# A change to a kernel

A Trainium2 kernel in Tile for eight cores. Each change is traced through the code before it is run; then its result is given, and at the end why.

## The inputs

From the reference program:

~~~python
kernel_name = 'mk_adaln_ffn_d1_seqx_r4_5d9366'
~~~

The reference program's inputs, by name, type and shape, before any split over the cores:

~~~text
x: bfloat16 [8, 256, 256]
cond_256: bfloat16 [8, 64]
L0_cond_q_right: bfloat16 [4, 64]
L0_cond_spectral_gate: bfloat16 [1, 1, 1, 64]
L0_ffn_router_w: bfloat16 [256, 8]
L0_ffn_router_b: bfloat16 [8]
L0_ffn_w1: bfloat16 [8, 256, 2048]
L0_ffn_b1: bfloat16 [8, 2048]
L0_ffn_w2: bfloat16 [8, 1024, 256]
L0_ffn_b2: bfloat16 [8, 256]
~~~

## The kernel

This version passes the check below.

~~~python
import ml_dtypes
import numpy as np
import concourse.bass as bass
import concourse.tile as tile
from concourse import mybir
BF = mybir.dt.bfloat16
F16 = mybir.dt.float16
F32 = mybir.dt.float32
I32 = mybir.dt.int32
ALU = mybir.AluOpType
ACTF = mybir.ActivationFunctionType
AX = mybir.AxisListType
CAPS = (48, 64)
SERVED = 32
GROUPS = [list(range(8))]
CORES = ("core_a", "core_b", "hbm")
def input_shard_spec():
    return {
        "x": (CORES, None, None),
    }
def _quaternion_table():
    left = [[(0, 1), (1, -1), (2, -1), (3, -1)],
            [(1, 1), (0, 1), (3, -1), (2, 1)],
            [(2, 1), (3, 1), (0, 1), (1, -1)],
            [(3, 1), (2, -1), (1, 1), (0, 1)]]
    right = [[(0, 1), (1, -1), (2, -1), (3, -1)],
             [(1, 1), (0, 1), (3, 1), (2, -1)],
             [(2, 1), (3, -1), (0, 1), (1, 1)],
             [(3, 1), (2, 1), (1, -1), (0, 1)]]
    conj = [1, -1, -1, -1]
    t = np.zeros((13, 2, 37), np.float32)
    for jj in range(2):
        for i in range(4):
            for a in range(4):
                q, s = left[i][a]
                t[q, jj, i * 4 + a] = s
        for jt in range(2):
            for a in range(4):
                q, s = right[a][2 * jt + jj]
                t[8 + q, jj, 16 + jt * 4 + a] = s * conj[q]
        t[12, jj, 24] = 1
        for r in range(8):
            t[r, jj, 25 + r] = 1
        for r in range(4):
            t[8 + r, jj, 33 + r] = 1
    return t.reshape(13, 74).astype(ml_dtypes.bfloat16)
def _serve_overflow(tc, ins, sb, ps, xr, oh, pos, over, rev, ones, ident, res):
    nc = tc.nc
    w1, b1, w2, b2 = (ins["L0_ffn_" + n] for n in ("w1", "b1", "w2", "b2"))
    w1v = w1.rearrange("e (k p) f -> p e k f", p=128)
    n_ = SERVED
    loose = dict(channel_multiplier=0, allow_small_or_imprecise_dtypes=True)
    lim = sb.tile([128, 2, 8], F32, name="o_lim")
    for t in range(2):
        nc.gpsimd.iota(lim[:, t, :], [[256, 8]], base=CAPS[t], **loose)
    slot = sb.tile([128, n_], F32, name="o_slot")
    nc.gpsimd.iota(slot[:], [[1, n_]], base=0, **loose)
    steps = sb.tile([1, 8, 8], F32, name="o_steps")
    nc.gpsimd.iota(steps[:], [[0, 8], [n_, 8]], base=0, **loose)
    base = sb.tile([1, 8], F32, name="o_base")
    nc.gpsimd.iota(base[:], [[256, 8]], base=CAPS[0], **loose)
    for t in range(2):
        nc.vector.scalar_tensor_tensor(lim[:, t, :], lim[:, t, :], pos[:, t:t + 1], oh[:, t, :],
                                       op0=ALU.is_le, op1=ALU.mult)
    beyond = sb.tile([128, 2], F32, name="o_beyond")
    nc.vector.reduce_max(beyond[:], lim[:], axis=AX.X)
    posx = sb.tile([128, 2], F32, name="o_posx")
    nc.vector.scalar_tensor_tensor(posx[:], pos[:], 1.0, beyond[:], op0=ALU.add, op1=ALU.mult)
    nc.vector.tensor_scalar_add(posx[:], posx[:], -1.0)
    ov = sb.tile([1, 8], F32, name="o_ov")
    nc.vector.tensor_tensor(ov[:], over[:, 0, :], over[:, 1, :], op=ALU.max)
    rem = sb.tile([1, 8], F32, name="o_rem")
    nc.vector.tensor_scalar_add(rem[:], over[:, 1, :], float(CAPS[1] - CAPS[0]))
    nc.vector.scalar_tensor_tensor(rem[:], ov[:], 0.0, rem[:], op0=ALU.is_gt, op1=ALU.mult)
    nc.vector.tensor_tensor(steps[:], rem[:].unsqueeze(2).to_broadcast([1, 8, 8]), steps[:], op=ALU.is_gt)
    n_steps = sb.tile([1, 1], F32, name="o_n")
    nc.vector.reduce_sum(n_steps[:], steps[:].rearrange("p e i -> p (e i)"), axis=AX.X)
    n_int = sb.tile([1, 1], I32, name="o_ni")
    nc.vector.tensor_copy(n_int[:], n_steps[:])
    top = sb.tile([1, 1], F32, name="o_top")
    hit = sb.tile([1, 8], F32, name="o_hit")
    mine = sb.tile([1, 8], F32, name="o_mine")
    eid = sb.tile([1, 1], I32, name="o_eid")
    off = sb.tile([1, 8], F32, name="o_off8")
    offb = sb.tile([1, 1], BF, name="o_offb")
    offs = sb.tile([128, 1], F32, name="o_off")
    posd = sb.tile([128, 2], F32, name="o_posd")
    go = sb.tile([128, 2, n_], BF, name="o_g")
    got = sb.tile([n_, 2, 128], BF, name="o_gt")
    xg = sb.tile([128, 2, n_], BF, name="o_xg")
    a1 = [sb.tile([128, 2, 512], BF, name=f"o_w1{i}") for i in range(4)]
    a2 = sb.tile([128, 8, 256], BF, name="o_w2")
    c1 = sb.tile([16, 128], BF, name="o_b1r")
    c2 = sb.tile([1, 256], BF, name="o_b2r")
    bias = sb.tile([128, 16], F32, name="o_b1")
    sig = sb.tile([128, 8, n_], BF, name="o_sg")
    h = sb.tile([128, 8, n_], BF, name="o_h")
    ysb = sb.tile([n_, 256], BF, name="o_y")
    count = nc.values_load(n_int[0:1, 0:1], min_val=0, max_val=64)
    with tc.For_i(0, count) as _:
        nc.vector.reduce_max(top[:], rem[:], axis=AX.X)
        nc.vector.scalar_tensor_tensor(hit[:], rem[:], top[:], rev[0:1, 0, :], op0=ALU.is_ge, op1=ALU.mult)
        nc.vector.reduce_max(top[:], hit[:], axis=AX.X)
        nc.vector.tensor_scalar(eid[:], top[:], -1.0, 8.0, op0=ALU.mult, op1=ALU.add)
        nc.vector.tensor_scalar(mine[:], rev[0:1, 0, :], top[:], None, op0=ALU.is_equal)
        nc.vector.tensor_tensor(off[:], mine[:], base[:], op=ALU.mult)
        nc.vector.reduce_max(offb[:], off[:], axis=AX.X)
        nc.vector.scalar_tensor_tensor(rem[:], mine[:], float(-n_), rem[:], op0=ALU.mult, op1=ALU.add)
        nc.vector.scalar_tensor_tensor(base[:], mine[:], float(n_), base[:], op0=ALU.mult, op1=ALU.add)
        e = nc.values_load(eid[0:1, 0:1], engines=[mybir.EngineType.SP], min_val=0, max_val=7)
        for q in range(2):
            for i in (1, 0):
                f0 = i * 1024 + q * 512
                nc.sync.dma_start(a1[2 * q + i][:], w1v[:, bass.ds(e, 1), :, f0:f0 + 512])
            if q == 0:
                nc.sync.dma_start(c1[:], b1[bass.ds(e, 1), :].rearrange("o (j p) -> (o j) p", p=128))
                nc.sync.dma_start(c2[:], b2[bass.ds(e, 1), :])
        nc.sync.dma_start(a2[:], w2[bass.ds(e, 1), :, :].rearrange("o (j p) d -> p (o j) d", p=128))
        op_ = ps.tile([128, 1], F32, tag="b", name="o_op")
        nc.tensor.matmul(op_[:], ones[0:1, 0:128], offb[:], start=True, stop=True)
        nc.vector.tensor_copy(offs[:], op_[:])
        nc.vector.tensor_scalar(posd[:], posx[:], offs[:], None, op0=ALU.subtract)
        for t in range(2):
            nc.vector.tensor_scalar(go[:, t, :], slot[:], posd[:, t:t + 1], None, op0=ALU.is_equal)
        xp = ps.tile([128, 2, n_], F32, tag="b", name="o_xp")
        for d in range(2):
            for t in range(2):
                nc.tensor.matmul(xp[:, d, :], xr[:, t, d * 128:(d + 1) * 128], go[:, t, :],
                                 start=(d == 0 and t == 0), stop=(d == 1 and t == 1))
        nc.vector.tensor_copy(xg[:], xp[:])
        gp = ps.tile([n_, 2, 128], BF, tag="b", name="o_gp")
        for t in range(2):
            nc.tensor.transpose(gp[:, t, :], go[:, t, :], ident[:])
        nc.scalar.copy(got[:], gp[:])
        bp = ps.tile([128, 16], F32, tag="b", name="o_bp")
        nc.tensor.matmul(bp[:], c1[:], ident[0:16, 0:16], start=True, stop=True)
        nc.vector.tensor_copy(bias[:], bp[:])
        for q in range(2):
            hp = ps.tile([128, 4, 2, n_], F32, tag="b", name="o_hp")
            for j in range(4):
                for i in (1, 0):
                    for d in range(2):
                        nc.tensor.matmul(hp[:, j, i, :], a1[2 * q + i][:, d, j * 128:(j + 1) * 128],
                                         xg[:, d, :], start=(j == 0 and i == 1 and d == 0),
                                         stop=(j == 3 and i == 0 and d == 1))
            for j in range(4):
                k = 4 * q + j
                nc.scalar.activation(sig[:, k, :], hp[:, j, 1, :], ACTF.Sigmoid, bias=bias[:, 8 + k:9 + k])
            for j in range(4):
                k = 4 * q + j
                nc.vector.scalar_tensor_tensor(h[:, k, :], hp[:, j, 0, :], bias[:, k:k + 1], sig[:, k, :],
                                               op0=ALU.add, op1=ALU.mult)
        yp = ps.tile([n_, 256], F32, tag="b", name="o_yp")
        nc.tensor.matmul(yp[:], ones[0:1, 0:n_], c2[:], start=True, stop=False)
        for j in range(8):
            nc.tensor.matmul(yp[:], h[:, j, :], a2[:, j, :], start=False, stop=(j == 7))
        nc.scalar.copy(ysb[:], yp[:])
        rp = ps.tile([128, 2, 256], F32, tag="b", name="o_rp")
        for t in range(2):
            nc.tensor.matmul(rp[:, t, :], got[:, t, :], ysb[:], start=(t == 0), stop=(t == 1))
        nc.vector.tensor_tensor(res[:], rp[:], res[:], op=ALU.add)
def kernel(tc, ins, outs):
    nc = tc.nc
    ins = {k: v[tuple(slice(None) for _ in v.shape)] for k, v in ins.items()}
    x, out = ins["x"], outs[0][:, :, :]
    cond, qr, gate = ins["cond_256"], ins["L0_cond_q_right"], ins["L0_cond_spectral_gate"]
    rw, rb = ins["L0_ffn_router_w"], ins["L0_ffn_router_b"]
    w1, b1, w2, b2 = (ins["L0_ffn_" + n] for n in ("w1", "b1", "w2", "b2"))
    pid = nc.sync.partition_id()
    table = nc.inline_tensor(_quaternion_table(), name="quat_table")
    with (
        tc.sbuf_pool(name="sb", bufs=1) as sb,
        tc.sbuf_pool(name="hp", bufs=4) as hp,
        tc.psum_pool(name="ps", bufs=4) as ps,
        tc.psum_pool(name="psy", bufs=1) as psy,
        tc.manual_schedule(),
    ):
        gs = sb.tile([13, 64], BF, name="gs")
        nc.gpsimd.dma_start(gs[12:13, :], gate.rearrange("a b c d -> (a b c) d"))
        rwt = sb.tile([128, 4, 8], BF, name="rwt")
        rwv = rw.rearrange("(i c) e -> c i e", c=64)
        nc.gpsimd.dma_start(rwt[64:128], rwv)
        st = sb.tile([13, 2, 37], BF, name="st")
        nc.scalar.dma_start(st[:], table[:, :].rearrange("r (j c) -> r j c", j=2))
        nc.sync.dma_start(gs[0:8, :], cond[:, :])
        nc.sync.dma_start(gs[8:12, :], qr[:, :])
        xn = sb.tile([128, 2, 256], BF, name="xn")
        nc.scalar.dma_start(xn[:], x[0].rearrange("(p two) d -> p two d", two=2))
        nc.sync.dma_start(rwt[0:64], rwv)
        rbt = sb.tile([1, 8], BF, name="rbt")
        nc.sync.dma_start(rbt[:], rb.unsqueeze(0))
        nc.scalar.preload_act_table(ACTF.Sigmoid)
        w1t = sb.tile([128, 2, 2048], BF, name="w1t")
        w1v = w1.rearrange("e (k p) f -> p e k f", p=128)
        for k in range(2):
            nc.sync.dma_start(w1t[:, k, :], w1v[:, bass.ds(pid, 1), k, :])
        b1r = sb.tile([16, 128], BF, name="b1r")
        nc.sync.dma_start(b1r[:], b1[bass.ds(pid, 1), :].rearrange("o (j p) -> (o j) p", p=128))
        b2r = sb.tile([1, 256], BF, name="b2r")
        nc.sync.dma_start(b2r[:], b2[bass.ds(pid, 1), :])
        w2t = sb.tile([128, 8, 256], BF, name="w2t")
        nc.sync.dma_start(w2t[:], w2[bass.ds(pid, 1), :, :].rearrange("o (j p) d -> p (o j) d", p=128))
        ident = sb.tile([128, 128], BF, name="ident")
        nc.gpsimd.memset(ident[:], 1.0)
        nc.gpsimd.affine_select(
            out=ident[:], in_=ident[:], compare_op=ALU.is_equal, fill=0.0, base=0,
            pattern=[[1, 128]], channel_multiplier=-1,
        )
        tri = sb.tile([128, 128], BF, name="tri")
        nc.gpsimd.memset(tri[:], 1.0)
        nc.gpsimd.affine_select(
            out=tri[:], in_=tri[:], compare_op=ALU.is_gt, fill=0.0, base=0,
            pattern=[[1, 128]], channel_multiplier=-1,
        )
        rev = sb.tile([128, 2, 8], F32, name="rev")
        nc.gpsimd.iota(rev[:], [[0, 2], [-1, 8]], base=8, channel_multiplier=0,
                       allow_small_or_imprecise_dtypes=True)
        erow = sb.tile([1, 2, 8], BF, name="erow")
        nc.gpsimd.iota(erow[:], [[0, 2], [256, 8]], base=0, channel_multiplier=0,
                       allow_small_or_imprecise_dtypes=True)
        wtab = sb.tile([128, 512], F16, name="wtab")
        nc.gpsimd.iota(wtab[:], [[16, 4], [256, 8], [1, 16]], base=0, channel_multiplier=0,
                       allow_small_or_imprecise_dtypes=True)
        res = sb.tile([128, 2, 256], F32, name="res")
        ones = sb.tile([128, 512], BF, name="ones")
        nc.vector.memset(ones[:], 1.0)
        caps = sb.tile([1, 2, 8], F32, name="caps")
        nc.vector.memset(caps[:, 0, :], float(CAPS[0]))
        nc.vector.memset(caps[:, 1, :], float(CAPS[1]))
        half = sb.tile([128, 2], F32, name="half")
        nc.vector.memset(half[:], -0.5)
        i2 = sb.tile([128, 64], BF, name="i2")
        nc.vector.tensor_add(i2[:], ident[:, 0:64], ident[:, 64:128])
        yb = [psy.tile([128, 512], F32, name=f"yb{i}") for i in range(4)]
        def keep_warm(n, cols=512):
            for _ in range(n):
                nc.tensor.matmul(yb[3][:, 0:cols], ones[:, 0:128], ones[:, 0:cols], start=True, stop=True)
        keep_warm(4)
        keep_warm(1, 256)
        qp = ps.tile([128, 37], F32, tag="b", name="qp")
        nc.tensor.matmul(qp[0:64, :], gs[:], st[:, 0, :], start=True, stop=True)
        nc.tensor.matmul(qp[64:128, :], gs[:], st[:, 1, :], start=True, stop=True)
        keep_warm(1)
        keep_warm(1, 384)
        xt = sb.tile([128, 2, 2, 128], BF, name="xt")
        xtp = ps.tile([128, 2, 2, 128], BF, tag="b", name="xtp")
        for t in range(2):
            for d in range(2):
                nc.tensor.transpose(xtp[:, d, t, :], xn[:, t, d * 128:(d + 1) * 128], ident[:])
        q = sb.tile([128, 37], F32, name="q")
        nc.vector.tensor_copy(q[:], qp[:])
        sq = sb.tile([128, 12], F32, name="sq")
        nrm = sb.tile([128, 2], F32, name="nrm")
        for i, (a, b) in enumerate(((25, 33), (33, 37))):
            nc.vector.tensor_tensor_reduce(sq[:, a - 25:b - 25], q[:, a:b], q[:, a:b], 1.0, 1e-8,
                                           ALU.mult, ALU.add, nrm[:, i:i + 1])
        rs = sb.tile([128, 2], F32, name="rs")
        nc.gpsimd.tensor_tensor(rs[:], nrm[:], half[:], op=ALU.pow)
        pm = sb.tile([128, 2, 4, 4], F32, name="pm")
        nc.vector.tensor_tensor(
            pm[:],
            q[:, 0:16].rearrange("p (i a) -> p i a", i=4).unsqueeze(1).to_broadcast([128, 2, 4, 4]),
            q[:, 16:24].rearrange("p (t a) -> p t a", t=2).unsqueeze(2).to_broadcast([128, 2, 4, 4]),
            op=ALU.mult,
        )
        m = sb.tile([128, 2, 4], F32, name="m")
        nc.vector.reduce_sum(m[:], pm[:], axis=AX.X)
        rot = sb.tile([128, 8, 64], BF, name="rot")
        mf = m[:].rearrange("p t i -> p (t i)")
        nc.gpsimd.tensor_tensor(
            rot[:, 0:6, :], mf[:, 0:6].unsqueeze(2).to_broadcast([128, 6, 64]),
            i2[:].unsqueeze(1).to_broadcast([128, 6, 64]), op=ALU.mult)
        for c in range(6, 8):
            nc.scalar.activation(rot[:, c, :], i2[:], ACTF.Copy, scale=mf[:, c:c + 1])
        nc.scalar.copy(xt[:], xtp[:])
        wp = sb.tile([128, 2, 8, 4], F32, name="wp")
        nc.vector.tensor_tensor(
            wp[:],
            rwt[:].rearrange("p i e -> p e i").unsqueeze(1).to_broadcast([128, 2, 8, 4]),
            m[:].unsqueeze(2).to_broadcast([128, 2, 8, 4]),
            op=ALU.mult,
        )
        wr = sb.tile([128, 2, 8], F32, name="wr")
        nc.vector.reduce_sum(wr[:], wp[:], axis=AX.X)
        scg = sb.tile([128, 1], F32, name="scg")
        nc.vector.tensor_scalar(scg[:], rs[:, 0:1], rs[:, 1:2], q[:, 24:25], op0=ALU.mult, op1=ALU.mult)
        xts = sb.tile([128, 2, 2, 128], BF, name="xts")
        nc.scalar.activation(xts[:], xtp[:], ACTF.Copy, scale=scg[:])
        wrh = sb.tile([128, 2, 2, 8], BF, name="wrh")
        nc.vector.tensor_scalar(wrh[:, 0], wr[:], scg[:], None, op0=ALU.mult)
        nc.vector.scalar_tensor_tensor(wrh[:, 1], wr[:], scg[:], wrh[:, 0], op0=ALU.mult,
                                       op1=ALU.subtract)
        rotv = rot[:].rearrange("p (t i) c -> p t (i c)", t=2)
        keep_warm(2, 256)
        lg = ps.tile([128, 2, 8], F32, tag="b", name="lg")
        nc.tensor.matmul(lg[:, 0, :], ones[0:1, 0:128], rbt[:], start=True, stop=False)
        nc.tensor.matmul(lg[:, 1, :], ones[0:1, 0:128], rbt[:], start=False, stop=False)
        for h in range(2):
            for t in range(2):
                for d in range(2):
                    nc.tensor.matmul(lg[:, t, :], xt[:, d, t, :], wrh[:, h, d, :],
                                     start=False, stop=(t == 1 and d == 1 and h == 1))
        rk = ps.tile([128, 2, 8], F32, tag="b", name="rk")
        nc.tensor.matmul(rk[:].rearrange("p t e -> p (t e)"), ones[0:1, 0:128],
                         erow[:].rearrange("p t e -> p (t e)"), start=True, stop=False)
        xr = sb.tile([128, 2, 256], BF, name="xr")
        for t in range(2):
            xrp = ps.tile([128, 256], F32, tag="b", name="xrp")
            for d in range(2):
                nc.tensor.matmul(xrp[:], xts[:, d, t, :], rotv[:, d, :], start=(d == 0), stop=(d == 1))
            nc.scalar.copy(xr[:, t, :], xrp[:])
        keep_warm(1)
        mx = sb.tile([128, 2], F32, name="mx")
        nc.vector.reduce_max(mx[:], lg[:], axis=AX.X)
        hit = sb.tile([128, 2, 8], F32, name="hit")
        for t in range(2):
            nc.vector.scalar_tensor_tensor(hit[:, t, :], lg[:, t, :], mx[:, t:t + 1], rev[:, t, :],
                                           op0=ALU.is_ge, op1=ALU.mult)
        first = sb.tile([128, 2], F32, name="first")
        nc.vector.reduce_max(first[:], hit[:], axis=AX.X)
        oh = sb.tile([128, 2, 8], BF, name="oh")
        nc.vector.tensor_tensor(oh[:], rev[:], first[:].unsqueeze(2).to_broadcast([128, 2, 8]),
                                op=ALU.is_equal)
        nc.tensor.matmul(rk[:].rearrange("p t e -> p (t e)"), tri[:],
                         oh[:].rearrange("p t e -> p (t e)"), start=False, stop=False)
        nc.tensor.matmul(rk[:, 1, :], ones[:, 0:128], oh[:, 0, :], start=False, stop=True)
        cnt = ps.tile([1, 2, 8], F32, tag="b", name="cnt")
        for c, t in ((0, 0), (1, 0), (1, 1)):
            nc.tensor.matmul(cnt[:, c, :], ones[:, 0:1], oh[:, t, :], start=(c == 0), stop=(t == 1))
        keep_warm(2)
        sel = sb.tile([128, 2, 8], F32, name="sel")
        nc.vector.tensor_tensor(sel[:], rk[:], oh[:], op=ALU.mult)
        pos = sb.tile([128, 2], F32, name="pos")
        nc.vector.reduce_sum(pos[:], sel[:], axis=AX.X)
        g = sb.tile([128, 2, 512], BF, name="g")
        for t, c0, c1 in ((0, 0, 384), (1, 0, 384), (1, 384, 512)):
            nc.vector.tensor_scalar(g[:, t, c0:c1], wtab[:, c0:c1], pos[:, t:t + 1], None,
                                    op0=ALU.is_equal)
        over = sb.tile([1, 2, 8], F32, name="over")
        nc.vector.tensor_tensor(over[:], cnt[:], caps[:], op=ALU.subtract)
        flag = sb.tile([1, 1], I32, name="flag")
        nc.vector.reduce_max(flag[:], over[:].rearrange("p t e -> p (t e)"), axis=AX.X)
        nc.gpsimd.tensor_copy(res[:], xn[:])
        xs = [sb.tile([128, 8, 2, w], BF, name=f"xs{w}") for w in (48, 16)]
        xin = [sb.tile([128, 8, 2, w], BF, name=f"xin{w}") for w in (48, 16)]
        yi = [sb.tile([128, 3, 256], BF, name="yia"), sb.tile([128, 1, 256], BF, name="yib")]
        ys = [sb.tile([128, 3, 256], BF, name="ysa"), sb.tile([128, 1, 256], BF, name="ysb")]
        ob = [sb.tile([128, 256], BF, name=f"ob{t}") for t in range(2)]
        every = [sb.tile([128, 8, 256], BF, name=f"every{t}") for t in range(2)]
        with tc.collective(
            replica_groups=GROUPS,
            shared_outs=[a[:] for a in (*xin, *yi, *every)], sems=6,
        ) as cc:
            def dispatch(ph):
                inc = cc.remote_dma_broadcast_einops(
                    xin[ph][:].rearrange("p s d r -> p s (d r)"),
                    xs[ph][:].rearrange("p s d r -> p s (d r)"),
                    remote_sem=cc.sems[ph], rearrange="R p S f -> S p R f")
                cc.wait_inc(cc.sems[ph], inc, acquire=[xin[ph][:]])
            xgp = []
            for d in range(2):
                xgp.append(ps.tile([128, 512], F32, tag="b", name="xgp"))
                for t in range(2):
                    nc.tensor.matmul(xgp[d][:, 0:384], xr[:, t, d * 128:(d + 1) * 128], g[:, t, 0:384],
                                     start=(t == 0), stop=False)
                nc.tensor.matmul(xgp[d][:, 384:512], xr[:, 1, d * 128:(d + 1) * 128], g[:, 1, 384:512],
                                 start=False, stop=True)
            for ph, c0, n in ((0, 0, 3), (1, 384, 1)):
                for d in range(2):
                    dst = xs[ph][:, :, d, :].rearrange("p e (n r) -> p n e r", n=n)
                    src = xgp[d][:, c0:c0 + 128 * n].rearrange("p (n e r) -> p n e r", n=n, e=8)
                    if d == 1:
                        nc.scalar.copy(dst, src)
                    else:
                        nc.vector.tensor_copy(dst, src)
                dispatch(ph)
            b1p = ps.tile([128, 16], F32, tag="b", name="b1p")
            nc.tensor.matmul(b1p[:], b1r[:], ident[0:16, 0:16], start=True, stop=True)
            b1c = sb.tile([128, 16], F32, name="b1c")
            nc.vector.tensor_copy(b1c[:], b1p[:])
            gt = sb.tile([128, 4, 2, 128], BF, name="gt")
            for t in range(2):
                gtp = ps.tile([128, 4, 128], BF, tag="b", name="gtp")
                for n in range(3 + t):
                    nc.tensor.transpose(gtp[:, n, :], g[:, t, n * 128:(n + 1) * 128], ident[:])
                nc.scalar.copy(gt[:, 0:3 + t, t, :], gtp[:, 0:3 + t, :])
            yparts = [[(0, 0, 0, 0, 256), (0, 256, 1, 0, 128), (1, 0, 2, 0, 256), (1, 256, 1, 128, 128)],
                      [(2, 0, 0, 0, 128), (3, 0, 0, 128, 128)]]
            def init_y(ph):
                for bank, c, _, f, w in yparts[ph]:
                    nc.tensor.matmul(yb[bank][:, c:c + w], ones[0:1, 0:128], b2r[:, f:f + w],
                                     start=(c == 0), stop=False)
            init_y(0)
            keep_warm(2)
            overflow = nc.values_load(flag[0:1, 0:1], min_val=-64, max_val=256)
            with tc.If(overflow > 0):
                _serve_overflow(tc, ins, sb, ps, xr, oh, pos, over, rev, ones, ident, res)
            hs = {}
            def ffn1(ph, j):
                nn = 3 if ph == 0 else 1
                w = nn * 128
                if ph == 0:
                    hps = [ps.tile([128, 512], F32, tag="b", name="hps")[:, 0:w] for _ in range(2)]
                else:
                    both = ps.tile([128, 512], F32, tag="b", name="hps")
                    hps = [both[:, 0:w], both[:, w:2 * w]]
                for i, ag in enumerate((1, 0)):
                    for d in range(2):
                        nc.tensor.matmul(
                            hps[i],
                            w1t[:, d, ag * 1024 + j * 128: ag * 1024 + (j + 1) * 128],
                            xin[ph][:, :, d, :].rearrange("p k (n r) -> p n k r", n=nn),
                            start=(d == 0 and (ph == 0 or i == 0)),
                            stop=(d == 1 and (ph == 0 or i == 1)))
                sig = hp.tile([128, 384], BF, tag="sg", name="sg")
                nc.scalar.activation(sig[:, 0:w], hps[0], ACTF.Sigmoid, bias=b1c[:, 8 + j:9 + j])
                h = hp.tile([128, 384], BF, tag="h", name="h")
                nc.vector.scalar_tensor_tensor(h[:, 0:w], hps[1], b1c[:, j:j + 1], sig[:, 0:w],
                                               op0=ALU.add, op1=ALU.mult)
                hs[ph, j] = h
            def ffn2(ph, j):
                h = hs.pop((ph, j))
                for i, (bank, c, n, f, w) in enumerate(yparts[ph]):
                    nc.tensor.matmul(yb[bank][:, c:c + w], h[:, n * 128:(n + 1) * 128],
                                     w2t[:, j, f:f + w], start=False, stop=(j == 7 and (ph == 1 or c > 0)))
                if j < 7:
                    return
                for bank, c, n, f, w in yparts[ph]:
                    dst, src = ys[ph][:, n, f:f + w], yb[bank][:, c:c + w]
                    if bank % 2 == 0:
                        nc.vector.tensor_copy(dst, src)
                    else:
                        nc.scalar.copy(dst, src)
                inc = cc.remote_dma_broadcast_einops(
                    yi[ph][:], ys[ph][:], remote_sem=cc.sems[2 + ph],
                    rearrange="R (S r) n d -> S (R r) n d")
                cc.wait_inc(cc.sems[2 + ph], inc, acquire=[yi[ph][:]])
            for j in range(8):
                ffn1(0, j)
                if j >= 2:
                    ffn2(0, j - 2)
            init_y(1)
            ffn1(1, 0)
            ffn2(0, 6)
            ffn1(1, 1)
            ffn2(0, 7)
            ffn1(1, 2)
            ffn1(1, 3)
            for j in range(4, 8):
                ffn1(1, j)
                ffn2(1, j - 4)
            for j in range(4, 8):
                ffn2(1, j)
            ops = []
            for t in range(2):
                op_ = ps.tile([128, 256], F32, tag="b", name="op")
                ops.append(op_)
                for n in range(3):
                    nc.tensor.matmul(op_[:], gt[:, n, t, :], yi[0][:, n, :],
                                     start=(n == 0), stop=(n == 2 and t == 0))
            ov = out.rearrange("b (p t) d -> t p b d", t=2)
            for t in range(2):
                if t == 1:
                    nc.tensor.matmul(ops[1][:], gt[:, 3, 1, :], yi[1][:, 0, :], start=False, stop=True)
                nc.vector.tensor_tensor(ob[t][:], ops[t][:], res[:, t, :], op=ALU.add)
                inc = cc.remote_dma_broadcast_einops(
                    every[t][:], ob[t][:], remote_sem=cc.sems[4 + t], repeat="R p f -> S p R f")
                cc.wait_inc(cc.sems[4 + t], inc, acquire=[every[t][:]])
                (nc.sync if t == 0 else nc.scalar).dma_start(ov[t], every[t][:])
~~~

## The check

Each version is built for the chip and then run in the instruction-level simulator with its race detector on. The run must end, and the outputs must be finite and agree with the reference within bounds. A version can fail by a data race, a semaphore race, a deadlock, NaN or inf, wrong values, a read of memory that it has not written, or a refusal by the build. The simulator fills memory that was never written with NaN and refuses most reads of bytes that still belong to an earlier tile. Tile gives a tile its slot at its first write; tiles of one tag take their slots in the order in which the code first writes them, while other ready work may be reordered; a deadlock over slots is found when the kernel is built.

## Change 1, to the kernel above

~~~diff
--- before.py
+++ after.py
@@ -324,9 +324,9 @@
         nc.tensor.matmul(rk[:].rearrange("p t e -> p (t e)"), tri[:],
                          oh[:].rearrange("p t e -> p (t e)"), start=False, stop=False)
         nc.tensor.matmul(rk[:, 1, :], ones[:, 0:128], oh[:, 0, :], start=False, stop=True)
-        cnt = ps.tile([1, 2, 8], F32, tag="b", name="cnt")
+        cnt = ps.tile([128, 2, 8], F32, tag="b", name="cnt")
         for c, t in ((0, 0), (1, 0), (1, 1)):
-            nc.tensor.matmul(cnt[:, c, :], ones[:, 0:1], oh[:, t, :], start=(c == 0), stop=(t == 1))
+            nc.tensor.matmul(cnt[:, c, :], ones[:, 0:128], oh[:, t, :], start=(c == 0), stop=(t == 1))
         keep_warm(2)
         sel = sb.tile([128, 2, 8], F32, name="sel")
         nc.vector.tensor_tensor(sel[:], rk[:], oh[:], op=ALU.mult)
@@ -337,12 +337,13 @@
             nc.vector.tensor_scalar(g[:, t, c0:c1], wtab[:, c0:c1], pos[:, t:t + 1], None,
                                     op0=ALU.is_equal)
         over = sb.tile([1, 2, 8], F32, name="over")
-        nc.vector.tensor_tensor(over[:], cnt[:], caps[:], op=ALU.subtract)
+        nc.vector.tensor_tensor(over[:], cnt[0:1], caps[:], op=ALU.subtract)
         flag = sb.tile([1, 1], I32, name="flag")
         nc.vector.reduce_max(flag[:], over[:].rearrange("p t e -> p (t e)"), axis=AX.X)
         nc.gpsimd.tensor_copy(res[:], xn[:])
-        xs = [sb.tile([128, 8, 2, w], BF, name=f"xs{w}") for w in (48, 16)]
-        xin = [sb.tile([128, 8, 2, w], BF, name=f"xin{w}") for w in (48, 16)]
+        xs = [sb.tile([128, 8, w], BF, name=f"xs{w}") for w in (96, 34)]
+        xin = [sb.tile([128, 8, w], BF, name=f"xin{w}") for w in (96, 34)]
+        nc.scalar.copy(xs[1][:, :, 32:34], cnt[:, 1, :].unsqueeze(2).to_broadcast([128, 8, 2]))
         yi = [sb.tile([128, 3, 256], BF, name="yia"), sb.tile([128, 1, 256], BF, name="yib")]
         ys = [sb.tile([128, 3, 256], BF, name="ysa"), sb.tile([128, 1, 256], BF, name="ysb")]
         ob = [sb.tile([128, 256], BF, name=f"ob{t}") for t in range(2)]
@@ -353,9 +354,7 @@
         ) as cc:
             def dispatch(ph):
                 inc = cc.remote_dma_broadcast_einops(
-                    xin[ph][:].rearrange("p s d r -> p s (d r)"),
-                    xs[ph][:].rearrange("p s d r -> p s (d r)"),
-                    remote_sem=cc.sems[ph], rearrange="R p S f -> S p R f")
+                    xin[ph][:], xs[ph][:], remote_sem=cc.sems[ph], rearrange="R p S f -> S p R f")
                 cc.wait_inc(cc.sems[ph], inc, acquire=[xin[ph][:]])
             xgp = []
             for d in range(2):
@@ -367,7 +366,7 @@
                                  start=False, stop=True)
             for ph, c0, n in ((0, 0, 3), (1, 384, 1)):
                 for d in range(2):
-                    dst = xs[ph][:, :, d, :].rearrange("p e (n r) -> p n e r", n=n)
+                    dst = xs[ph][:, :, d * 16 * n:(d + 1) * 16 * n].rearrange("p e (n r) -> p n e r", n=n)
                     src = xgp[d][:, c0:c0 + 128 * n].rearrange("p (n e r) -> p n e r", n=n, e=8)
                     if d == 1:
                         nc.scalar.copy(dst, src)
@@ -391,7 +390,6 @@
                     nc.tensor.matmul(yb[bank][:, c:c + w], ones[0:1, 0:128], b2r[:, f:f + w],
                                      start=(c == 0), stop=False)
             init_y(0)
-            keep_warm(2)
             overflow = nc.values_load(flag[0:1, 0:1], min_val=-64, max_val=256)
             with tc.If(overflow > 0):
                 _serve_overflow(tc, ins, sb, ps, xr, oh, pos, over, rev, ones, ident, res)
@@ -406,10 +404,14 @@
                     hps = [both[:, 0:w], both[:, w:2 * w]]
                 for i, ag in enumerate((1, 0)):
                     for d in range(2):
+                        dst, src = hps[i], xin[ph][:, :, d * 16 * nn:(d + 1) * 16 * nn]
+                        if ph == 0:
+                            src = src.rearrange("p k (n r) -> p n k r", n=nn)
+                        else:
+                            dst = dst.rearrange("p (k r) -> p k r", k=8).shape_from_register(shapes[1])
+                            src = src.shape_from_register(shapes[0])
                         nc.tensor.matmul(
-                            hps[i],
-                            w1t[:, d, ag * 1024 + j * 128: ag * 1024 + (j + 1) * 128],
-                            xin[ph][:, :, d, :].rearrange("p k (n r) -> p n k r", n=nn),
+                            dst, w1t[:, d, ag * 1024 + j * 128: ag * 1024 + (j + 1) * 128], src,
                             start=(d == 0 and (ph == 0 or i == 0)),
                             stop=(d == 1 and (ph == 0 or i == 1)))
                 sig = hp.tile([128, 384], BF, tag="sg", name="sg")
@@ -435,7 +437,18 @@
                     yi[ph][:], ys[ph][:], remote_sem=cc.sems[2 + ph],
                     rearrange="R (S r) n d -> S (R r) n d")
                 cc.wait_inc(cc.sems[2 + ph], inc, acquire=[yi[ph][:]])
+            wide = sb.tile([1, 2], F32, name="wide")
+            width = sb.tile([1, 1], I32, name="width")
+            shapes = [nc.tensor.shape_register(i) for i in range(2)]
+            def measure():
+                nc.vector.reduce_max(wide[:, 0:1], xin[1][0:1, :, 32], axis=AX.X)
+                nc.vector.tensor_scalar(wide[:, 1:2], wide[:, 0:1], -48.0, 1.0, op0=ALU.add, op1=ALU.max)
+                nc.vector.tensor_scalar(width[:], wide[:, 1:2], 16.0, None, op0=ALU.min)
+                w = nc.values_load(width[0:1, 0:1], engines=[mybir.EngineType.PE], min_val=1, max_val=16)
+                nc.tensor.move_shape(shapes, [[(34, 8), (1, w)], [(16, 8), (1, w)]])
             for j in range(8):
+                if j == 4:
+                    measure()
                 ffn1(0, j)
                 if j >= 2:
                     ffn2(0, j - 2)
~~~

### Trace

1. The hunks, in order.
   - `cnt` grows from `[1, 2, 8]` to `[128, 2, 8]` (PSUM tag `b`), with `ones[:, 0:128]` stationary.
   - `over` reads `cnt[0:1]`. `xs` and `xin` become `[128, 8, 96]` and `[128, 8, 34]`. A ScalarE copy writes columns 32:34 of `xs[1]`.
   - `dispatch` sends the whole tiles. The gather copies slice `d * 16 * n`.
   - `keep_warm(2)` after `init_y(0)` goes.
   - `ffn1` phase 1 gives both output and moving operand shapes from registers.
   - `wide`, `width`, `shapes` and `measure()` are new; `measure()` runs at j == 4.

2. The count matmuls. The order is (c,t) = (0,0) with start, then (1,0) and (1,1) without. The first covers 8 columns on 128 partitions, and the Trainium skill's PSUM page says such a start clears the written bits of the whole bank over the quadrants written. So (1,0) finds clear bits in columns 8..15 and overwrites, and (1,1) adds. Every partition then holds count0 in columns 0..7 and the full count in 8..15. `cnt[0:1]` against `caps` is `[1, 2, 8]` on both sides. The meaning of `over` is unchanged.

3. The added copy `nc.scalar.copy(xs[1][:, :, 32:34], cnt[:, 1, :]...)`. Shapes are `[128, 8, 2]` on both sides, PSUM read by ScalarE, SBUF written in bf16. A count of at most 256 is exact in bf16. Its neighbours on ScalarE are the `xr` copies before and the `xgp` d = 1 copies after; it waits only on PE work already queued and on VectorE's `over`, traced before it, so slot `b` of `cnt` is freed before any wait that depends on it.

4. Are all 34 columns of `xs[1]` written before `dispatch(1)`? For ph = 1, n = 1: d = 0 writes 0:16, d = 1 writes 16:32, and the count copy writes 32:34. For ph = 0, n = 3: 0:48 and 48:96. Complete. On arrival `xin[1][p, s, 32]` is the count that source s has for this core's expert, covered by `acquire=[xin[ph][:]]`.

5. `measure()`. `xin[1][0:1, :, 32]` is a `[1, 8]` read with step 34. Count 40 gives -8, then max 1 gives 1. Count 57 gives 9. Count 70 gives 22, then min 16 gives 16. `width` is written as I32 and loaded on PE, within 1..16. Is the bound enough for the tokens? `wtab` at n = 3 is 48 + 256e + r, so phase 1 slot r holds position 48 + r, and the largest used r is count - 49. Width count - 48 covers it.

6. Can the wait inside `measure()` stall for ever? VectorE and PE stop at j = 4 for `xin[1]`, whose sends by every core precede the FFN loop. Nothing in those sends needs ffn1(0,4). The `yi` exchange comes later. No cycle. `ffn1(1, 0)` comes after the loop, so the shapes are set before their first use.

7. Phase 0 operands: `xin[0][:, :, 0:48]` and `[:, :, 48:96]` rearranged with n = 3, r = 16 give 3·8·16 = 384 columns into `hps[i]`. Same values as before.

8. Phase 1 operands. `src = xin[1][:, :, d*16:(d+1)*16]` has dims (34, 8), (1, 16), replaced by (34, 8), (1, w). `dst` is `[128, 8, 16]`, replaced by (16, 8), (1, w). Both count 8w elements, and the largest output offset is 7·16 + 15 = 127, inside `hps[i]`. In bounds at every w.

9. Accumulation in phase 1: (i=0, d=0) starts and clears the bank; (0,1) adds; (1,0) overwrites its clear columns 128 + 16k + r, r < w; (1,1) adds. For the addressed columns the values are right.

10. Which columns does the reader take? The reading lines are unchanged: `nc.scalar.activation(sig[:, 0:w], hps[0], ACTF.Sigmoid, ...)` with the Python `w = 128`, and `scalar_tensor_tensor(h[:, 0:w], hps[1], ...)`, again 128 columns. Writers of `both`: only the four matmuls. With register width 1, written columns in `hps[0]` are 0, 16, 32, ..., 112: 8 of 128. Columns 1..15, 17..31 and so on are read and not written by this tile. With width 9, 72 of 128 are written. Only width 16 fills all 128.

11. Does something else fill them? `both` is a fresh `ps.tile` of tag `b`; no memset touches it, and a start clears bits, not data, by the same PSUM page. The slot's earlier users are phase 0 `hps` tiles, 384 columns wide, so the leftover bytes are finite numbers of an earlier tile. On the silicon that would be harmless: unused slots have a zero column in `g`, so `gt` multiplies the rubbish in `yi` by 0. That reasoning closes wrong values, but not the read itself: the check refuses most reads of bytes that still belong to an earlier tile.

12. Could width be 16 everywhere, so the question never arises? That needs some source with at least 64 of its 256 tokens for the expert, on every one of eight cores. One source's counts sum to 256, an average of 32 per expert, and capacities of 48 and 64 with a rarely served overflow suggest most counts below 64. All eight experts reaching 64 would be a strange draw; any core short of it reads unwritten columns at ffn1(1,0). The input values are not printed, so this is near certain rather than proved.

13. Remaining places. The removed `keep_warm(2)` wrote `yb[3]`, which `init_y(1)` restarts at c = 0, so no result hangs on it. `ident`, `b1r` and `yi` paths are untouched. Whether a register-shaped write is taken by the simulator as covering the full static extent is not printed; if so, the leftovers would pass silently.

14. Weighing: counts, dispatch, width arithmetic, ordering and bounds hold. The one fault is the full 128-column read of `hps[0]` by the Sigmoid, and of `hps[1]` by `scalar_tensor_tensor`, after matmuls that wrote 8w columns of each. It comes first at ffn1(1,0), on every schedule, on any core with width below 16. The forecast is a refused read of another tile's leftover PSUM bytes.

Verdict before the run: it reads memory that it has not written, or goes out of bounds (chance of passing: 17 in 100).

### Result

The version read memory that it had not written, or went out of bounds.

~~~text
concourse.bass_interp.WorkerFailure: Worker process crashed during simulation: 1 (exit code 1), 2 (exit code 1), 3 (exit code 1), 4 (exit code 1), 5 (exit code 1), 6 (exit code 1), 7 (exit code 1), 8 (exit code 1)
Worker 1 raised RuntimeError: Attempt to read data for psum tensor hps_639 (id: 41) accessed memory that's potentially conflicting with
- hps_609 (line 401, id: 37)
(The other workers' errors are in this exception's `raised`, and on stderr.)
~~~

## Trying a fix

Steps 10 and 11 found it: `hps_639` (id 41) is likely a phase 1 `both`, and `hps_609` (line 401, id 37) the phase 0 tile likely earlier in its slot. A full-width zero matmul must open the group, because both readers and `ffn2` take 128 columns.

~~~diff
--- before.py
+++ after.py
@@ -403,4 +403,5 @@
                     both = ps.tile([128, 512], F32, tag="b", name="hps")
                     hps = [both[:, 0:w], both[:, w:2 * w]]
+                    nc.tensor.matmul(both[:, 0:2 * w], ones[0:1, 0:128], zero[:], start=True, stop=False)
                 for i, ag in enumerate((1, 0)):
                     for d in range(2):
@@ -413,5 +414,5 @@
                         nc.tensor.matmul(
                             dst, w1t[:, d, ag * 1024 + j * 128: ag * 1024 + (j + 1) * 128], src,
-                            start=(d == 0 and (ph == 0 or i == 0)),
+                            start=(d == 0 and ph == 0),
                             stop=(d == 1 and (ph == 0 or i == 1)))
                 sig = hp.tile([128, 384], BF, tag="sg", name="sg")
@@ -440,4 +441,6 @@
             wide = sb.tile([1, 2], F32, name="wide")
             width = sb.tile([1, 1], I32, name="width")
+            zero = sb.tile([1, 256], BF, name="zero")
+            nc.vector.memset(zero[:], 0.0)
             shapes = [nc.tensor.shape_register(i) for i in range(2)]
             def measure():
~~~

The zero matmul writes all 256 columns read in phase 1 and sets their bits, so the four register-shaped matmuls add to zero and the other columns stay finite. Their slots remain unused in `g`. `zero` takes 512 bytes per partition, and the new write stays on TensorE, so no new cycle over slots arises. The risk left is a fault of the register shapes or the count columns that the crash hid. Chance of passing: 84 in 100.

The patched version passed the check.

The pass confirms that columns no register-shaped matmul had written caused the refusal; the patched version was not run on a chip. The patch cures this, but adds 256 streamed columns per phase 1 call: `32w + 256` against the original 512, so above width 8 it streams more. "must open the group" is too strong: a VectorE memset of `both[:, 0:256]` before the matmuls is another place, untested.

## Why change 1 failed

The deciding rule comes from the check's statement: most reads of bytes that still belong to an earlier tile are refused, whatever later becomes of the values. Before the change the static matmul outputs covered all 128 columns of each half of `both`, the same 128 that its readers take.

On a chip the leftovers would be phase 0 sums, finite, and affect only slots at or beyond the count, whose columns in `g`, hence rows in `gt`, are zero. Only the checker objects.

The trace in hindsight. Steps 10 and 11 decided it, and they hold. Step 12's guess, that some core has a width below 16, rested on input values not printed; the crash of all eight workers fits it, though no width is printed. Step 13's open doubt, whether a register-shaped write counts as covering its full static extent, is settled: it did not shield the read, and a static write over the same columns did. Step 14's claim that the fault comes first at `ffn1(1, 0)` is likely; the message gives ids, not j.

To carry over. When a matmul's output shape moves to a register, compare the columns written at the smallest width with the static slice its readers take, and ask whether the unwritten rest belongs to this tile or to an earlier one in the slot.
